# A change to a kernel

A Trainium2 kernel in raw Bass. Each change is traced through the code before it is run; then its result is given, and at the end why.

## The inputs

The reference program's inputs, by name, type and shape:

~~~text
r_item_emb_d128: float32 [2048, 128]
r_item_id: int32 [2048]
r_likes_level: int32 [2048]
r_views_level: int32 [2048]
r_item_seq: int32 [2048, 50]
L0_rec_item_table: float32 [91718, 128]
L0_rec_cate_table: float32 [11, 128]
L0_rec_mm_w: float32 [128, 128]
L0_rec_mm_b: float32 [128]
L0_rec_mm_ln_g: float32 [128]
L0_rec_mm_ln_b: float32 [128]
L0_rec_aw1: float32 [512, 64]
L0_rec_ab1: float32 [64]
L0_rec_aw2: float32 [64, 1]
L0_rec_ab2: float32 [1]
L0_rec_se_w1: float32 [5, 2]
L0_rec_se_b1: float32 [2]
L0_rec_se_w2: float32 [2, 5]
L0_rec_se_b2: float32 [5]
L0_rec_bil_W: float32 [4, 128, 128]
L0_rec_cross_K: float32 [2, 1920, 1920]
L0_rec_cross_bias: float32 [2, 1920]
L0_rec_w1: float32 [1920, 512]
L0_rec_b1: float32 [512]
L0_rec_ln1g: float32 [512]
L0_rec_ln1b: float32 [512]
L0_rec_w2: float32 [512, 256]
L0_rec_b2: float32 [256]
L0_rec_ln2g: float32 [256]
L0_rec_ln2b: float32 [256]
L0_rec_w3: float32 [256, 1]
L0_rec_b3: float32 [1]
~~~

## The kernel

This version passes the check below. Parts that the changes do not touch are left out, as marked.

~~~python
from contextlib import ExitStack
import concourse.bass as bass
from concourse import mybir
ALU = mybir.AluOpType
ACT = mybir.ActivationFunctionType
AX = mybir.AxisListType
F32 = mybir.dt.float32
F32R = mybir.dt.float32r
I32 = mybir.dt.int32
P = 128
EMB = 128
SEQ = 50
HID = 64
FIELDS = 5
FEATS = FIELDS + FIELDS * (FIELDS - 1) // 2
TILES = (4, 4, 4, 4)
CHUNKS = len(TILES)
BASE = tuple(sum(TILES[:c]) for c in range(CHUNKS))
TPC = max(TILES)
NB = TPC * P
GRP = 10
SUB = 5
NG = SEQ // GRP
KG = 5
# ... lines 25 to 32 stand in the diff
LEAST = -3.0e38
MASKED = -1.0e9
DMA = 16
ROWS = {}
_at = 0
for _name, _n in (("mm_b", EMB), ("mm_g", EMB), ("mm_lb", EMB), ("ab1", HID), ("aw2", HID), ("b1", H1),
                  ("b2", H2), ("se_w1", 2 * FIELDS), ("se_b1", 2), ("se_w2", 2 * FIELDS), ("se_b2", FIELDS),
                  ("ab2", 1), ("b3", 1)):
    ROWS[_name] = (_at, _at + _n)
    _at += _n
NROWS = _at
IMG_ROWS = ROWS["ab1"][0]
COLS = {}
_at = 0
for _name, _n in (("g1", 4), ("lb1", 4), ("g2", 2), ("lb2", 2), ("w3", 2), ("cb", 2 * FEATS), ("ab1t", 1), ("aw2h", 2)):
    COLS[_name] = (_at, _at + _n)
    _at += _n
NCOLS = _at
BLOCKS = 2 * FEATS * UNITS
STREAM = BLOCKS + FEATS
STEPS = 2 * FEATS
GROUP_STEPS = {
    4: [[1 + 6 * j + g for g in range(NG)] for j in range(4)],
    3: [[1 + 8 * j + g + g // 3 for g in range(NG)] for j in range(3)],
    2: [[1 + 12 * j + 2 * g for g in range(NG)] for j in range(2)],
}
class Step:
    def __init__(self, chunk, k):
        self.chunk, self.k = chunk, k
        self.layer, self.n = (None, None) if chunk is None else divmod(k, FEATS)
# ... lines 63 to 65 left out
        self.fc = TILES[chunk - 1] if chunk else 0
def make_plan():
    lead = 3
    open_steps = lead + NG * TILES[0] + 5
# ... lines 70 to 73 left out
    for j in range(TILES[0]):
        where.append([lead + NG * j + g for g in range(NG)])
    for c in range(1, CHUNKS):
        at = open_steps + STEPS * (c - 1)
        where += [[at + k for k in ks] for ks in GROUP_STEPS[TILES[c]]]
    for t, ks in enumerate(where):
# ... lines 80 to 85 left out
        if t >= SBUFS:
            assert max(s - 5, 0) > where[t - SBUFS][-1] + 4
    return plan[:open_steps], [plan[open_steps + STEPS * c:open_steps + STEPS * (c + 1)] for c in range(CHUNKS)]
LOADS = ((0, 8), (8, FEATS))
SPLITS = {4: (0, 1), 5: (2, 3), 6: (4,), 7: (5,), 8: (6,), 9: (7,), 10: (8, 9), 11: (10,), 12: (11,), 13: (12,), 14: (13,)}
def link(eng, sem, ins):
    ins.then_inc(sem, 1)
    eng.wait_ge(sem, 1).then_inc(sem, -1)
def build(nc, idx_d, table_d, cate_d, embT_d, rows_d, cols_d, mmw_d, aw1_d, bil_d, kx_d, w1_d, w2_d, out_d, ntiles):
    assert sum(TILES) == ntiles
    with ExitStack() as ctx:
        def sb(name, shape, dt=F32):
            return ctx.enter_context(nc.sbuf_tensor(name, shape, dt))
        def ps(name, shape):
            return ctx.enter_context(nc.psum_tensor(name, shape, F32))
        def sem(name):
            return ctx.enter_context(nc.semaphore(name))
        dnn_d = nc.dram_tensor("dnn_scratch", (ntiles, P, FEATS, P), F32, kind="Internal").ap()
        img_d = nc.dram_tensor("img_scratch", (ntiles, P, EMB), F32, kind="Internal").ap()
        xps = ps("xps", [P, BANKS + 1, 512])
        FCB = BANKS
        mps = xps[:, FCB, :]
        aps = ps("aps", [P, 2 * 512])
        tps = aps[:, 0:SUB * P]
        gps = aps[:, SUB * P:(SUB + 1) * P]
# ... lines 111 to 129 stand in the diff
        hidT = sb("hidT", [P, SUB * P])
        idx_all = sb("idx_all", [P, ntiles, SEQ + 3], I32)
        S = sb("S", [P, SBUFS, FIELDS, EMB])
        tT = sb("tT", [P, 2, P])
        negT = sb("negT", [P, 2, P])
        keep = sb("keep", [P, 2, SEQ])
        mbias = sb("mbias", [P, 2, SEQ])
        sc = sb("sc", [P, NG, GRP])
        pw = sb("pw", [P, GRP])
        nmax = sb("nmax", [P, NG])
        corr = sb("corr", [P, NG])
        gsum = sb("gsum", [P, NG])
        rsum = sb("rsum", [P, NG])
        tiny = sb("tiny", [P, 35])
        cb = tiny[:, 0:2]
        avec = tiny[:, 2:3]
        aconst = tiny[:, 3:4]
        gmax = tiny[:, 4:5]
        rinv = tiny[:, 6:7]
        eps = tiny[:, 8:9]
        se2 = tiny[:, 17:19]
        z5 = tiny[:, 19:24]
        g5 = tiny[:, 24:29]
        fstats = tiny[:, 29:35]
        acc = sb("acc", [P, 2, EMB])
        hist = sb("hist", [P, EMB])
        tgt = sb("tgt", [P, EMB])
        fmv = sb("fmv", [P, TPC, 2])
        fsd = sb("fsd", [P, TPC])
        frstd = sb("frstd", [P, TPC])
        se10 = sb("se10", [P, 2 * FIELDS])
        dn = sb("dn", [P, TPC * H1 // P, P])
        h1 = dn[:].rearrange("p f b -> p (f b)").rearrange("p (t n) -> p t n", t=TPC)
        def h1_T(j):
            return h1[:, j, :].rearrange("p (k b) -> p k b", b=P)
        def h2(j):
            return h1[:, j, 0:H2]
        def pairs(T):
            return [range(2 * q, min(2 * q + 2, T)) for q in range((T + 1) // 2)]
        def g2T(js, k):
            return h1[:, js[0]:js[-1] + 1, H2 + k * P:H2 + (k + 1) * P]
        logits = sb("logits", [P, ntiles])
        probs = sb("probs", [P, ntiles])
        ident = sb("ident", [P, P])
        rows = sb("rows", [P, NROWS - IMG_ROWS])
        cols = sb("cols", [P, NCOLS])
        A3 = sb("A3", [P, HID])
        A02 = sb("A02", [P, 2 * HID])
# ... lines 178 to 184 stand in the diff
        img_mv = eT[:, 1, 6 * ntiles:8 * ntiles].rearrange("p (t s) -> p t s", s=2)
        img_sd = eT[:, 1, 8 * ntiles:9 * ntiles]
        def row(name):
            a, b = ROWS[name]
            return rows[:, a - IMG_ROWS:b - IMG_ROWS]
        def col(name, k, n=1):
            a, _ = COLS[name]
            return cols[:, a + k:a + k + n]
        consts_in = sem("consts_in")
        late_in = sem("late_in")
        consts_ok = sem("consts_ok")
        ident_ok = sem("ident_ok")
        ident_z = sem("ident_z")
        idx_in = sem("idx_in")
        img_in = sem("img_in")
        img_mm = sem("img_mm")
        img_var = sem("img_var")
        img_sd_ready = sem("img_sd_ready")
        img_norm = sem("img_norm")
        img_gelu = sem("img_gelu")
        img_stored = sem("img_stored")
        img_landed = [sem(f"img_landed{i}") for i in range(SBUFS)]
        act_done = sem("act_done")
        dve_done = sem("dve_done")
        raw_landed = [sem(f"raw_landed{i}") for i in range(WRING)]
# ... lines 210 to 213 left out
        hi_done = sem("hi_done")
        w_ready = sem("w_ready")
        x_ready = sem("x_ready")
# ... lines 217 to 220 left out
        xhi_done = sem("xhi_done")
# ... lines 222 to 237 left out
        scaled = sem("scaled")
# ... lines 239 to 250 left out
        se_ready = sem("se_ready")
        seT_ready = sem("seT_ready")
        dn_full = sem("dn_full")
        h1n_ready = sem("h1n_ready")
        fT_ready = sem("fT_ready")
        g_ready = sem("g_ready")
        fmm_ready = sem("fmm_ready")
        h2n_ready = sem("h2n_ready")
        logits_ready = sem("logits_ready")
        lexp_ready = sem("lexp_ready")
        probs_ready = sem("probs_ready")
        probsT_ready = sem("probsT_ready")
        res_ready = sem("res_ready")
        out_stored = sem("out_stored")
        NCONST = 4
        opening, chunks = make_plan()
        TOTAL = CHUNKS * STREAM
        def width(w):
            return KG * P if w % STREAM < BLOCKS else H1
        def raw_slot(w):
            return w % WRING
        def split_slot(w):
            return w % RING
        def span(c):
# ... lines 275 to 280 stand in the diff
        @block.sync
        def _(sp):
            sp.dma_start(idx_all[:], idx_d).then_inc(idx_in, DMA)
            sp.dma_start(dn[:].rearrange("p f b -> p (f b)"), embT_d).then_inc(img_in, DMA)
            sp.dma_start(mmw, mmw_d).then_inc(img_in, DMA)
            sp.dma_start(img_rows.rearrange("p q n -> p (q n)"), rows_d[:, 0:IMG_ROWS]).then_inc(img_in, DMA)
            sp.dma_start(rows[:], rows_d[:, IMG_ROWS:NROWS]).then_inc(consts_in, DMA)
            sp.dma_start(cols[:], cols_d).then_inc(consts_in, DMA)
            sp.dma_start(aw1, aw1_d.rearrange("(q p) n -> p q n", p=P)).then_inc(consts_in, DMA)
            sp.dma_start(bil[:], bil_d.rearrange("i d e -> d i e")).then_inc(late_in, DMA)
            sp.dma_start(w2[:], w2_d.rearrange("(k p) n -> p k n", p=P)).then_inc(late_in, DMA)
            for w in range(TOTAL):
                if w >= WRING:
                    sp.wait_ge(w_free, 1).then_inc(w_free, -1)
                b = w % STREAM
                src = kx_d[b] if b < BLOCKS else w1_d[(b - BLOCKS) * P:(b - BLOCKS + 1) * P, :]
                sp.dma_start(raw[:, raw_slot(w), 0:width(w)], src).then_inc(raw_landed[raw_slot(w)], DMA)
            sp.wait_ge(res_ready, 1).then_inc(res_ready, -1)
            sp.dma_start(out_d, tgt[0:ntiles, :]).then_inc(out_stored, DMA)
            sp.wait_ge(out_stored, DMA)
        @block.gpsimd
        def _(pool):
            nc.gpsimd.memset(ident[:], 0.0).then_inc(ident_z, 1)
            pool.wait_ge(ident_z, 1).then_inc(ident_z, -1)
# ... lines 305 to 328 left out
        def _(pe):
            mm = nc.tensor.matmul
            def images():
                pe.wait_ge(img_in, 3 * DMA)
                for t in range(ntiles):
                    last = mm(xps[:, t // 4, (t % 4) * P:(t % 4 + 1) * P], dn[:, t, :], mmw, start=True, stop=True)
# ... lines 335 to 349 left out
            def hidden():
                pe.wait_ge(te_ready, 1).then_inc(te_ready, -1)
                for a, b in ((0, 512), (512, SUB * P)):
                    if a:
                        pe.wait_ge(hscore_free, 1).then_inc(hscore_free, -1)
                    for u in range(2):
                        last = mm(hsum[u * HID:(u + 1) * HID, a:b], A12[:], eT[:, u, a:b], start=True, stop=False)
                    if b == SUB * P:
                        last.then_inc(eT_free, 2)
                    for u in range(2):
                        last = mm(hsum[u * HID:(u + 1) * HID, a:b], A3[:], teT[:, u, a:b], start=False, stop=True)
                last.then_inc(h_ready, 1)
            def score():
                pe.wait_ge(hid_ready, 1).then_inc(hid_ready, -1)
                for s in range(SUB):
                    last = mm(hscore[:, 2 * s:2 * s + 2], hidT[:, s * P:(s + 1) * P], col("aw2h", 0, 2), start=True, stop=True)
# ... lines 366 to 384 left out
            def products(c, layer, n, kg):
                Xh, Xl = (X0h, X0l) if layer == 0 else (X1h, X1l)
                T = TILES[c]
                out = by_tile(xps[:, n % BANKS, :], c)
                if kg == 0:
                    pe.wait_ge(bank_free, 1).then_inc(bank_free, -1)
                w = c * STREAM + (layer * FEATS + n) * UNITS + kg
                low = raw_slot(w)
                pe.wait_ge(w_ready, 1).then_inc(w_ready, -1)
                for i in range(KG):
                    k = kg * KG + i
                    if n == 0:
                        pe.wait_ge(x_ready, 1).then_inc(x_ready, -1)
                    wh, wl = Wh[:, split_slot(w), i * P:(i + 1) * P], Wl[:, low, i * P:(i + 1) * P]
                    m0 = mm(out, wh, Xh[:, 0:T, k, :], start=(k == 0), stop=False)
                    m1 = mm(out, wh, Xl[:, 0:T, k, :], start=False, stop=False)
                    m2 = mm(out, wl, Xh[:, 0:T, k, :], start=False, stop=(k == FEATS - 1))
                    if i == 0:
                        m0.then_inc(split_free, 1)
                        if c and layer == 0 and n == 0 and kg == 0:
# ... lines 405 to 409 left out
            def w1_products(c):
                T = TILES[c]
                assert T > 1
                tiles = [b for b in (0, 1, 3, 2) if b < T]
                for k in range(FEATS):
                    pe.wait_ge(w_ready, 1).then_inc(w_ready, -1)
                    pe.wait_ge(x_ready, 1).then_inc(x_ready, -1)
                    w = c * STREAM + BLOCKS + k
                    s, low = split_slot(w), raw_slot(w)
                    for b in tiles:
                        if k == 0 and b < BANKS:
# ... lines 421 to 423 left out
                        out = xps[:, b, :]
                        xh, xl = X0h[:, b, k, :], X0l[:, b, k, :]
# ... lines 426 to 437 left out
                for b in range(T, BANKS):
                    pe.wait_ge(bank_free, 1).then_inc(bank_free, -1)
            def fc_turn1(j, bank=FCB):
# ... lines 441 to 443 left out
                for k in range(H1 // P):
                    last = nc.tensor.transpose(xps[:, bank, k * P:(k + 1) * P], h1[:, j, k * P:(k + 1) * P], ident[:])
                last.then_inc(fT_ready, 1)
            def fc_w2(j, bank=FCB):
# ... lines 448 to 450 left out
                for k in range(H1 // P):
                    last = mm(xps[:, bank, 0:H2], h1_T(j)[:, k, :], w2[:, k, :], start=(k == 0), stop=(k == H1 // P - 1))
                last.then_inc(fmm_ready, 1)
            def fc_turn2(js, bank=FCB):
# ... lines 455 to 457 left out
                for k in range(H2 // P):
                    for i, j in enumerate(js):
                        at = (len(js) * k + i) * P
                        last = nc.tensor.transpose(xps[:, bank, at:at + P], h2(j)[:, k * P:(k + 1) * P], ident[:])
                last.then_inc(fT_ready, 1)
            def fc_w3(T):
                pe.wait_ge(g_ready, len(pairs(T))).then_inc(g_ready, -len(pairs(T)))
                pe.wait_ge(bank4_free, 1).then_inc(bank4_free, -1)
                for j in range(T):
                    for k in range(H2 // P):
                        last = mm(mps[:, j:j + 1], g2T([j], k)[:, 0, :], col("w3", k), start=(k == 0),
# ... lines 469 to 486 left out
            def step(p):
                T, k = p.fc, p.k
                products(p.chunk, p.layer, p.n, 0)
# ... lines 490 to 503 left out
                products(p.chunk, p.layer, p.n, 1)
# ... lines 505 to 508 left out
                products(p.chunk, p.layer, p.n, 2)
# ... lines 510 to 528 left out
            T = TILES[-1]
# ... lines 530 to 539 left out
            nc.tensor.transpose(xps[0:ntiles, FCB, 0:P], probs[:, :], ident[:]).then_inc(probsT_ready, 1)
        @block.scalar
        def _(act):
            af = nc.scalar.activation
            def done(ins):
                link(act, act_done, ins)
            def images():
                act.wait_ge(img_var, 1).then_inc(img_var, -1)
                af(img_sd, img_mv[:, :, 1], ACT.Sqrt, bias=eps[:]).then_inc(img_sd_ready, 1)
                act.wait_ge(img_norm, 1).then_inc(img_norm, -1)
                flat = dn[:].rearrange("p t n -> p (t n)")
                af(flat, flat, ACT.Gelu).then_inc(img_gelu, 1)
# ... lines 552 to 557 left out
            def copy_eT(u, swing=None):
                act.wait_ge(tp_ready, 1).then_inc(tp_ready, -1)
                act.wait_ge(eT_free, 1).then_inc(eT_free, -1)
                if swing is not None:
                    done(af(tT[:, swing % 2, :], gps, ACT.Copy))
                    act.sem_inc(tT_ready, 1)
                done(af(eT[:, u, :], tps, ACT.Copy))
                act.sem_inc(tp_free, 1)
                act.sem_inc(eT_ready, 1)
            def copy_tT(t):
                act.wait_ge(tp_ready, 1).then_inc(tp_ready, -1)
                done(af(tT[:, t % 2, :], gps, ACT.Copy))
                act.sem_inc(tp_free, 1)
                act.sem_inc(tT_ready, 1)
            def exps(g):
                act.wait_ge(sc_ready, 1).then_inc(sc_ready, -1)
                if g:
                    af(corr[:, g:g + 1], nmax[:, g - 1:g], ACT.Exp, scale=-1.0, bias=nmax[:, g:g + 1])
                done(af(pw[:], sc[:, g, :], ACT.Exp, bias=nmax[:, g:g + 1], accum_out=gsum[:, g:g + 1]))
                act.sem_inc(p_ready, 1)
            def weigh(g):
                for s in range(GRP):
                    x = e[:, g * GRP + s, :]
                    last = af(x, x, ACT.Copy, scale=pw[:, s:s + 1])
                last.then_inc(weighed, 1)
            def tail_gate():
                act.wait_ge(gate_ready, 1).then_inc(gate_ready, -1)
                af(g5[:], g5[:], ACT.Exp, scale=-1.0).then_inc(gexp_ready, 1)
            def tail_copy(t):
                if 0 < t <= TILES[0]:
                    act.wait_ge(dn_free, 1).then_inc(dn_free, -1)
                elif t:
                    act.wait_ge(dnn_stored, DMA * (t - TILES[0]))
                act.wait_ge(tp_ready, 1).then_inc(tp_ready, -1)
                done(af(dn[:, 0:FIELDS, :].rearrange("p s b -> p (s b)"), tps, ACT.Copy))
                act.sem_inc(tp_free, 1)
                act.sem_inc(S_free, 1)
                act.sem_inc(seT_ready, 1)
            def tail_store(t):
                act.wait_ge(dn_full, 1).then_inc(dn_full, -1)
                act.dma_start(dnn_d[t], dn[:, 0:FEATS, :]).then_inc(dnn_stored, DMA)
            def tail_hi(j):
                act.wait_ge(dn_full, 1).then_inc(dn_full, -1)
                af(X0h[:, j, :, :], dn[:, 0:FEATS, :], ACT.Copy).then_inc(hi_done, 1)
# ... lines 602 to 615 stand in the diff
                    if k == a:
# ... lines 617 to 627 stand in the diff
            def fc_gelu1(j, bank=FCB):
                act.wait_ge(fT_ready, 1).then_inc(fT_ready, -1)
                for k in range(H1 // P):
                    last = af(h1_T(j)[:, k, :], xps[:, bank, k * P:(k + 1) * P], ACT.Gelu, scale=col("g1", k), bias=col("lb1", k))
                done(last)
                if bank == FCB:
                    act.sem_inc(bank4_free, 1)
                act.sem_inc(g_ready, 1)
            def fc_gelu2(js, bank=FCB):
                act.wait_ge(fT_ready, 1).then_inc(fT_ready, -1)
                n = len(js)
                for k in range(H2 // P):
                    last = af(g2T(js, k), xps[:, bank, n * k * P:n * (k + 1) * P].rearrange("p (t b) -> p t b", t=n),
                              ACT.Gelu, scale=col("g2", k), bias=col("lb2", k))
                done(last)
                if bank == FCB:
# ... lines 644 to 651 stand in the diff
                if p.summed:
                    exps(p.summed[1])
                    weigh(p.summed[1])
                if p.gate is not None:
                    tail_gate()
                if p.lift is not None:
                    tail_copy(p.lift)
                if p.grp:
                    copy_eT(0)
                    copy_eT(1, p.swing)
                elif p.swing is not None:
                    copy_tT(p.swing)
                if p.pair is not None:
                    tail_hi(p.pair)
            def step(p):
                c, k, T = p.chunk, p.k, p.fc
                if c and k == 0:
                    r_hi(c, FEATS - 1)
                unit(c, 3 * k)
                if p.fetch is not None:
                    head_fetch(p.fetch)
                if p.summed:
                    exps(p.summed[1])
                    weigh(p.summed[1])
                if p.n or p.layer:
                    x_hi(*((c, p.layer, p.n - 1) if p.n else (c, 0, FEATS - 1)))
# ... lines 678 to 690 left out
                if p.pair is not None:
                    tail_store(p.pair)
                if p.grp:
                    copy_eT(1, p.swing)
                elif p.swing is not None:
                    copy_tT(p.swing)
                unit(c, 3 * k + 2)
                if T and k in (1, T + 2):
                    fc_sd(T)
            def w1_stage(c):
                for k in range(FEATS):
                    unit(c, BLOCKS + k)
                    if k == 0:
                        x_hi(c, 1, FEATS - 1)
                    if c + 1 < CHUNKS:
                        if k == 0:
                            rows_load(c + 1)
                        for r in SPLITS.get(k, ()):
                            r_hi(c + 1, r)
            act.sem_inc(S_free, SBUFS)
            act.sem_inc(tp_free, 1)
            act.sem_inc(eT_free, 2)
            act.wait_ge(consts_ok, 1).then_inc(consts_ok, -1)
            images()
# ... lines 715 to 722 stand in the diff
                w1_stage(c)
            T = TILES[-1]
            fc_sd(T)
            for j in range(T):
                fc_gelu1(j, j)
            fc_sd(T)
            for q, js in enumerate(pairs(T)):
                fc_gelu2(js, q)
            act.wait_ge(logits_ready, 1).then_inc(logits_ready, -1)
            af(probs[:], logits[:], ACT.Exp, scale=-1.0).then_inc(lexp_ready, 1)
        @block.vector
        def _(dve):
            v = nc.vector
            def done(ins):
                link(dve, dve_done, ins)
            def images():
                dve.wait_ge(img_mm, 1).then_inc(img_mm, -1)
                psum = xps[:].rearrange("p k n -> p (k n)").rearrange("p (t n) -> p t n", n=EMB)
                def wide(q):
                    return img_rows[:, q:q + 1, :].to_broadcast([P, ntiles, EMB])
                done(v.tensor_tensor(dn[:], psum, wide(0), ALU.add))
                for t in range(ntiles):
                    last = v.bn_stats(img_stats[:, t, :], dn[:, t, :])
                done(last)
# ... lines 747 to 751 left out
                for t in range(ntiles):
                    last = v.tensor_scalar(dn[:, t, :], dn[:, t, :], img_mv[:, t, 0:1], img_sd[:, t:t + 1],
                                           ALU.subtract, ALU.mult)
                done(last)
                done(v.tensor_tensor(dn[:], dn[:], wide(1), ALU.mult))
                v.tensor_tensor(dn[:], dn[:], wide(2), ALU.add).then_inc(img_norm, 1)
            def head_aim(t):
# ... lines 759 to 761 left out
                done(v.tensor_tensor(tgt[:], S[:, b, 2, :], S[:, b, 3, :], ALU.add))
                dve.sem_inc(tgt_ready, 1)
                done(v.tensor_scalar(keep[:, par, :], idx_all[:, t, 0:SEQ], 0.0, None, ALU.not_equal))
                done(v.tensor_scalar(mbias[:, par, :], idx_all[:, t, 0:SEQ], 0.0, MASKED, ALU.is_equal, ALU.mult))
            def head_neg(t):
                par = t % 2
                dve.wait_ge(m_ready, 1).then_inc(m_ready, -1)
                done(v.tensor_scalar(negT[:, par, :], mps[:, P:2 * P], col("ab1t", 0), -1.0, ALU.add, ALU.mult))
                done(v.tensor_scalar(cb[:, par:par + 1], mps[:, 2 * P:2 * P + 1], aconst[:], None, ALU.add))
                dve.sem_inc(bank4_free, 1)
            def times_target(t):
                par = t % 2
                dve.wait_ge(eT_ready, 2).then_inc(eT_ready, -2)
                v.tensor_tensor(teT[:].rearrange("p u (s b) -> p (u s) b", b=P), eT[:].rearrange("p u (s b) -> p (u s) b", b=P),
                                tT[:, par:par + 1, :].to_broadcast([P, GRP, P]), ALU.mult).then_inc(te_ready, 1)
# ... lines 777 to 781 left out
            def softmax_max(t, g):
# ... lines 783 to 785 left out
                done(v.scalar_tensor_tensor(out=sc[:, g, :], in0=hscore, scalar=cb[:, par:par + 1], in1=keep[:, par, k],
                                            op0=ALU.add, op1=ALU.mult))
                dve.sem_inc(hscore_free, 1)
                done(v.tensor_tensor(sc[:, g, :], sc[:, g, :], mbias[:, par, k], ALU.add))
                done(v.tensor_reduce(gmax[:], sc[:, g, :], AX.X, ALU.max))
                before = nmax[:, g - 1:g] if g else -LEAST
                v.tensor_scalar(nmax[:, g:g + 1], gmax[:], -1.0, before, ALU.mult, ALU.min).then_inc(sc_ready, 1)
            def softmax_sum(g):
# ... lines 794 to 796 left out
                else:
                    done(v.scalar_tensor_tensor(out=rsum[:, g:g + 1], in0=rsum[:, g - 1:g], scalar=corr[:, g:g + 1],
                                                in1=gsum[:, g:g + 1], op0=ALU.mult, op1=ALU.add))
                if g == NG - 1:
                    done(v.reciprocal(rinv[:], rsum[:, g:g + 1]))
            def history(t, g):
# ... lines 803 to 806 left out
                done(v.tensor_reduce(hist[:] if g else acc[:, par, :], x, AX.X, ALU.add))
                dve.sem_inc(e_free, 1)
                if g:
                    done(v.scalar_tensor_tensor(out=acc[:, par, :], in0=acc[:, par, :], scalar=corr[:, g:g + 1],
                                                in1=hist[:], op0=ALU.mult, op1=ALU.add))
            def tail_fold(t):
                b = t % SBUFS
                done(v.tensor_scalar(S[:, b, 4, :], acc[:, t % 2, :], rinv[:], None, ALU.mult))
                done(v.tensor_reduce(z5[:], S[:, b, :, :], AX.X, ALU.add))
                w1v = row("se_w1").rearrange("p (j f) -> p j f", j=2)
                done(v.scalar_tensor_tensor(out=se10[:].rearrange("p (j f) -> p j f", j=2),
                                            in0=z5[:].rearrange("p (o f) -> p o f", o=1).to_broadcast([P, 2, FIELDS]),
                                            scalar=1.0 / EMB, in1=w1v, op0=ALU.mult, op1=ALU.mult))
                done(v.tensor_reduce(se2[:], se10[:].rearrange("p (j f) -> p j f", j=2), AX.X, ALU.add))
                done(v.tensor_tensor(se2[:], se2[:], row("se_b1"), ALU.add))
                done(v.tensor_scalar(se2[:], se2[:], 0.0, None, ALU.max))
                w2v = row("se_w2").rearrange("p (f j) -> p f j", j=2)
                done(v.tensor_tensor(se10[:].rearrange("p (f j) -> p f j", j=2),
                                     se2[:].rearrange("p (o j) -> p o j", o=1).to_broadcast([P, FIELDS, 2]), w2v, ALU.mult))
                done(v.tensor_reduce(g5[:], se10[:].rearrange("p (f j) -> p f j", j=2), AX.X, ALU.add))
                done(v.tensor_tensor(g5[:], g5[:], row("se_b2"), ALU.add))
                dve.sem_inc(gate_ready, 1)
            def tail_gate_apply(t):
                b = t % SBUFS
                dve.wait_ge(gexp_ready, 1).then_inc(gexp_ready, -1)
                done(v.tensor_scalar(g5[:], g5[:], 1.0, None, ALU.add))
                done(v.reciprocal(g5[:], g5[:]))
                done(v.tensor_tensor(S[:, b, :, :], S[:, b, :, :],
                                     g5[:].rearrange("p (f o) -> p f o", o=1).to_broadcast([P, FIELDS, EMB]), ALU.mult))
                dve.sem_inc(se_ready, 1)
            def tail_pairs():
                dve.wait_ge(m_ready, 1).then_inc(m_ready, -1)
                at = FIELDS
                for i in range(4):
                    n = FIELDS - 1 - i
                    v.tensor_tensor(dn[:, at:at + n, :], dn[:, i + 1:FIELDS, :],
                                    mps[:, i * P:(i + 1) * P].rearrange("p (o b) -> p o b", o=1).to_broadcast([P, n, P]),
                                    ALU.mult).then_inc(dve_done, 1)
                    at += n
                dve.wait_ge(dve_done, 4).then_inc(dve_done, -4)
                dve.sem_inc(bank4_free, 1)
                dve.sem_inc(dn_full, 1)
            def tail_lo(j):
                dve.wait_ge(hi_done, 1).then_inc(hi_done, -1)
                hi = X0h[:, j, :, :].bitcast(F32)
                done(v.tensor_tensor(X0l[:, j, :, :], dn[:, 0:FEATS, :], hi, ALU.subtract))
                dve.sem_inc(dn_free, 1)
            def w_lo(w):
                rs, slot, n = raw_slot(w), split_slot(w), width(w)
                dve.wait_ge(hi_done, 1).then_inc(hi_done, -1)
                v.tensor_tensor(Wl[:, rs, 0:n], raw[:, rs, 0:n], Wh[:, slot, 0:n].bitcast(F32),
                                ALU.subtract).then_inc(lo_done, 1)
            def w_out():
                dve.wait_ge(lo_done, 1).then_inc(lo_done, -1)
                dve.sem_inc(w_ready, 1)
# ... lines 862 to 881 stand in the diff
                    done(v.tensor_tensor(xn, xn, X1h[:, 0:T, n, :].bitcast(F32), ALU.add))
                    done(v.tensor_tensor(xn, xn, X1l[:, 0:T, n, :].bitcast(F32), ALU.add))
                dve.sem_inc(xnew_ready, 1)
                if layer == 1 and n == FEATS - 1 and c + 1 < CHUNKS:
                    dve.sem_inc(x1_free, 1)
            def x_lo(c, layer, n):
# ... lines 888 to 899 stand in the diff
                done(v.bn_aggr(fmv[:, j, :], fstats[:]))
            def fc_rstd(T):
                dve.wait_ge(fsd_ready, 1).then_inc(fsd_ready, -1)
                done(v.reciprocal(frstd[:, 0:T], fsd[:, 0:T]))
            def fc_norm(j, x):
                return v.tensor_scalar(x, x, fmv[:, j, 0:1], frstd[:, j:j + 1], ALU.subtract, ALU.mult)
            def fc_norms1(T):
                fc_rstd(T)
                for j in range(T):
                    fc_norm(j, h1[:, j, :]).then_inc(h1n_ready, 1)
            def fc_bias2(j, bank=FCB):
                dve.wait_ge(fmm_ready, 1).then_inc(fmm_ready, -1)
                done(v.tensor_tensor(h2(j), xps[:, bank, 0:H2], row("b2"), ALU.add))
                if bank == FCB:
                    dve.sem_inc(bank4_free, 1)
            def fc_norms2(T):
                fc_rstd(T)
                for js in pairs(T):
                    if len(js) > 1:
                        done(fc_norm(js[0], h2(js[0])))
                    fc_norm(js[-1], h2(js[-1])).then_inc(h2n_ready, 1)
            def fc_logits(c):
                dve.wait_ge(fmm_ready, 1).then_inc(fmm_ready, -1)
                done(v.tensor_scalar(logits[:, BASE[c]:BASE[c] + TILES[c]], mps[:, 0:TILES[c]], row("b3"), None, ALU.add))
                dve.sem_inc(bank4_free, 1)
            def h1_bias(b):
                done(v.tensor_tensor(h1[:, b, :], xps[:, b, :], row("b1"), ALU.add))
                dve.sem_inc(bank_free if b < BANKS else bank4_free, 1)
            def h1_rest(c):
                dve.wait_ge(mm_done, 1).then_inc(mm_done, -1)
                for b in range(1, TILES[c]):
                    h1_bias(b)
                if TILES[c] < BANKS:
                    dve.sem_inc(bank_free, BANKS - TILES[c])
            def opening_step(p):
                if p.neg is not None:
                    head_neg(p.neg)
                if p.summed:
                    softmax_max(*p.summed)
                if p.open:
                    hidden_max(p.open[0])
                if p.summed:
                    history(*p.summed)
                if p.pair is not None:
                    tail_pairs()
                if p.grp:
                    times_target(p.grp[0])
                if p.gate is not None:
                    tail_gate_apply(p.gate)
                if p.fold is not None:
                    tail_fold(p.fold)
                if p.aim is not None:
                    head_aim(p.aim)
                if p.pair is not None:
                    tail_lo(p.pair)
            def step(p):
                c, k, T = p.chunk, p.k, p.fc
                prev = (c, p.layer, p.n - 1) if p.n else (c, 0, FEATS - 1) if p.layer else None
# ... lines 958 to 964 stand in the diff
                    h1_rest(c - 1)
                unit(c, 3 * k)
                if prev:
                    x_scale(*prev)
                unit_out(c, 3 * k)
                if T and 3 <= k < T + 3:
                    fc_bias2(k - 3)
                if p.neg is not None:
                    head_neg(p.neg)
                if prev:
                    x_end(*prev)
                if T and k == T + 2:
                    fc_stats(T - 1, h2(T - 1))
                    dve.sem_inc(fvar_ready, 1)
                if p.open:
                    hidden_max(p.open[0])
                if p.summed:
                    history(*p.summed)
                unit(c, 3 * k + 1)
                if prev:
                    x_lo(*prev)
                unit_out(c, 3 * k + 1)
                if T and k == T + 5:
                    fc_logits(c - 1)
                if p.pair is not None:
                    tail_pairs()
                if p.grp:
                    times_target(p.grp[0])
                unit(c, 3 * k + 2)
                unit_out(c, 3 * k + 2)
                if p.gate is not None:
                    tail_gate_apply(p.gate)
                if p.fold is not None:
                    tail_fold(p.fold)
                if p.aim is not None:
                    head_aim(p.aim)
                if T and k == 0:
                    for j in range(T):
                        fc_stats(j, h1[:, j, :])
                    dve.sem_inc(fvar_ready, 1)
                if T and k == 1:
                    fc_norms1(T)
                if T and 3 <= k < T + 2:
                    fc_stats(k - 3, h2(k - 3))
                if T and k == T + 2:
                    fc_norms2(T)
# ... lines 1011 to 1017 stand in the diff
                        dve.wait_ge(mm_done, 1).then_inc(mm_done, -1)
                        h1_bias(0)
                    unit(c, BLOCKS + k)
                    unit_out(c, BLOCKS + k)
                    if k == 0:
                        x_lo(c, 1, FEATS - 1)
                    if c + 1 < CHUNKS:
                        for r in SPLITS.get(k, ()):
                            r_lo(c + 1, r)
            dve.sem_inc(bank_free, BANKS)
            dve.sem_inc(bank4_free, 1)
            dve.sem_inc(hscore_free, 1)
            done(v.memset(eps[:], EPS))
# ... lines 1031 to 1037 stand in the diff
            done(v.tensor_reduce(aconst[:], part, AX.X, ALU.add))
            done(v.tensor_tensor(aconst[:], aconst[:], row("ab2"), ALU.add))
            done(v.tensor_copy(A3[:], aw1[:, 3, :]))
            done(v.tensor_tensor(A12[:], aw1[:, 1, :], aw1[:, 2, :], ALU.subtract))
            done(v.tensor_scalar(col("cb", 0, FEATS), col("cb", 0, FEATS), 1.0, None, ALU.add))
            dve.sem_inc(consts_ok, 2)
            dve.wait_ge(idx_in, DMA)
            images()
# ... lines 1046 to 1052 stand in the diff
            for c in range(CHUNKS):
                for p in chunks[c]:
                    step(p)
                w1_stage(c)
            c, T = CHUNKS - 1, TILES[-1]
            fc_stats(0, h1[:, 0, :])
            dve.wait_ge(mm_done, 1).then_inc(mm_done, -1)
            for j in range(1, T):
                h1_bias(j)
                fc_stats(j, h1[:, j, :])
            if T < BANKS:
                dve.sem_inc(bank_free, BANKS - T)
            dve.sem_inc(fvar_ready, 1)
            fc_norms1(T)
            for j in range(T):
                fc_bias2(j, j)
                fc_stats(j, h2(j))
            dve.sem_inc(fvar_ready, 1)
            fc_norms2(T)
            fc_logits(c)
            dve.sem_inc(logits_ready, 1)
            dve.wait_ge(lexp_ready, 1).then_inc(lexp_ready, -1)
            done(v.tensor_scalar(probs[:], probs[:], 1.0, None, ALU.add))
            done(v.reciprocal(probs[:], probs[:]))
            dve.sem_inc(probs_ready, 1)
            dve.wait_ge(probsT_ready, 1).then_inc(probsT_ready, -1)
            done(v.tensor_copy(tgt[0:ntiles, :], xps[0:ntiles, FCB, 0:P]))
            dve.sem_inc(res_ready, 1)
def kernel(**inputs):
    import numpy as np
    import concourse.bacc as bacc
    from concourse.bass_utils import run_bass_kernel_spmd as run
    x = {k.removeprefix("L0_rec_"): np.asarray(a) for k, a in inputs.items()}
    batch = x["r_item_seq"].shape[0]
    tiles = batch // P
    def column(name):
        return x[name].reshape(-1, 1)
    idx = np.concatenate([x["r_item_seq"], column("r_item_id"), column("r_likes_level"), column("r_views_level")], axis=1)
    rows = {"mm_b": x["mm_b"], "mm_g": x["mm_ln_g"], "mm_lb": x["mm_ln_b"], "ab1": x["ab1"], "aw2": x["aw2"], "b1": x["b1"],
            "b2": x["b2"], "se_w1": x["se_w1"].T, "se_b1": x["se_b1"], "se_w2": x["se_w2"].T, "se_b2": x["se_b2"],
            "ab2": x["ab2"], "b3": x["b3"]}
    blank = np.zeros(HID, np.float32)
    cols = {"g1": x["ln1g"], "lb1": x["ln1b"], "g2": x["ln2g"], "lb2": x["ln2b"], "w3": x["w3"], "cb": x["cross_bias"],
            "ab1t": np.tile(x["ab1"], 2), "aw2h": np.concatenate([x["aw2"].reshape(-1), blank, blank, x["aw2"].reshape(-1)])}
    host = {
        "idx": idx.reshape(tiles, P, SEQ + 3).transpose(1, 0, 2),
        "item_table": x["item_table"],
        "cate_table": x["cate_table"],
        "embT": x["r_item_emb_d128"].T,
        "rows": np.broadcast_to(np.concatenate([rows[k].reshape(-1) for k in ROWS]), (P, NROWS)),
        "cols": np.concatenate([cols[k].reshape(-1, P).T for k in COLS], axis=1),
        "mm_w": x["mm_w"],
        "aw1": x["aw1"],
        "bil_W": x["bil_W"],
        "cross_K": x["cross_K"].reshape(2, UNITS, KG, P, FEATS, P).transpose(0, 4, 1, 3, 2, 5)
                   .reshape(2 * FEATS * UNITS, P, KG * P),
# ... lines 1109 to 1115 stand in the diff
        arrays[f"in_{name}"] = a
        args.append(nc.dram_tensor(f"in_{name}", a.shape, mybir.dt.from_np(a.dtype), kind="ExternalInput").ap())
    out = nc.dram_tensor("out_probs", (tiles, P), F32, kind="ExternalOutput").ap()
    build(nc, *args, out, tiles)
    r = run(nc, [arrays], core_ids=[0])
    return r.results[0]["out_probs"].reshape(batch)
~~~

## The check

Each version is built for the chip and then run in the instruction-level simulator with its race detector on. The run must end, and the outputs must be finite and agree with the reference within bounds. A version can fail by a data race, a semaphore race, a deadlock, NaN or inf, wrong values, a read of memory that it has not written, or a refusal by the build. The simulator fills memory that was never written with NaN and refuses most reads of bytes that still belong to an earlier tile.

## Change 1, to the kernel above

~~~diff
--- before.py
+++ after.py
@@ -25,8 +25,9 @@
 UNITS = FEATS // KG
 H1 = 512
 H2 = 256
-RING = 3
-WRING = 5
+RING = 4
+WRING = 6
+LOOK = RING - 1
 SBUFS = 3
 BANKS = 3
 EPS = 1e-5
@@ -111,19 +112,19 @@
         hps = ps("hps", [P, 2 * 512])
         hsum = hps[:, 0:SUB * P]
         hscore = hps[:, SUB * P:SUB * P + GRP]
-        xraw_at = -(-nc.sbuf_base // 32) * 32
-        xraw = sb("xraw", [P, TPC, FEATS, P])
-        assert nc.sbuf_base == xraw_at + 4 * TPC * FEATS * P
-        X1l = nc.alloc_sbuf_tensor_at("X1l", [P, TPC, FEATS, P], F32R, offset=xraw_at)
+        x_at = -(-nc.sbuf_base // 32) * 32
+        x1f = sb("x1f", [P, TPC, FEATS, P])
+        x0f = sb("x0f", [P, TPC, FEATS, P])
+        assert nc.sbuf_base == x_at + 8 * TPC * FEATS * P
+        X1l = nc.alloc_sbuf_tensor_at("X1l", [P, TPC, FEATS, P], F32R, offset=x_at)
+        X0l = nc.alloc_sbuf_tensor_at("X0l", [P, TPC, FEATS, P], F32R, offset=x_at + 4 * TPC * FEATS * P)
         X0h = sb("X0h", [P, TPC, FEATS, P], F32R)
-        X0l = sb("X0l", [P, TPC, FEATS, P], F32R)
         X1h = sb("X1h", [P, TPC, FEATS, P], F32R)
         raw_at = -(-nc.sbuf_base // 32) * 32
         raw = sb("raw", [P, WRING, KG * P])
         assert nc.sbuf_base == raw_at + 4 * WRING * KG * P
         Wl = nc.alloc_sbuf_tensor_at("Wl", [P, WRING, KG * P], F32R, offset=raw_at)
         Wh = sb("Wh", [P, RING, KG * P], F32R)
-        xnew = sb("xnew", [P, NB])
         e = sb("e", [P, NG * GRP, EMB])
         eT = sb("eT", [P, 2, SUB * P])
         teT = sb("teT", [P, 2, SUB * P])
@@ -178,7 +179,7 @@
         A12 = sb("A12", [P, HID])
         bil = sb("bil", [P, 4, EMB])
         w2 = sb("w2", [P, H1 // P, H2])
-        aw1 = xnew[:, 0:4 * HID].rearrange("p (q n) -> p q n", q=4)
+        aw1 = x1f[:, 0, 0:2, :].rearrange("p f b -> p (f b)").rearrange("p (q n) -> p q n", q=4)
         img_rows = eT[:, 0, 0:IMG_ROWS].rearrange("p (q n) -> p q n", q=3)
         mmw = eT[:, 0, IMG_ROWS:IMG_ROWS + EMB]
         img_stats = eT[:, 1, 0:6 * ntiles].rearrange("p (t s) -> p t s", s=6)
@@ -275,6 +276,8 @@
             return TILES[c] * P
         def by_tile(x, c):
             return x.rearrange("p (t b) -> p t b", b=P)[:, 0:TILES[c], :]
+        def fresh(c, layer, n):
+            return (x1f, x0f)[layer][:, 0:TILES[c], n, :]
         def e_sub(g, u, s):
             return e[:, g * GRP + 2 * s + u, :]
         block = ctx.enter_context(nc.Block())
@@ -602,14 +605,14 @@
             def w_hi(w):
                 rs, n = raw_slot(w), width(w)
                 act.wait_ge(raw_landed[rs], DMA).then_inc(raw_landed[rs], -DMA)
-                if w > 1:
+                if w >= LOOK:
                     act.wait_ge(split_free, 1).then_inc(split_free, -1)
                 af(Wh[:, split_slot(w), 0:n], raw[:, rs, 0:n], ACT.Copy).then_inc(hi_done, 1)
             def rows_load(c):
                 act.wait_ge(x1_free, 1).then_inc(x1_free, -1)
                 act.wait_ge(dnn_stored, DMA * (BASE[c] + TILES[c] - TILES[0]))
                 for i, (a, b) in enumerate(LOADS):
-                    act.dma_start(xraw[:, 0:TILES[c], a:b, :],
+                    act.dma_start(x1f[:, 0:TILES[c], a:b, :],
                                   dnn_d[BASE[c]:BASE[c] + TILES[c], :, a:b, :].rearrange("t p f b -> p t f b")).then_inc(rows_landed[i], DMA)
             def r_hi(c, k):
                 for i, (a, _) in enumerate(LOADS):
@@ -617,11 +620,11 @@
                         act.wait_ge(rows_landed[i], c * DMA)
                 act.wait_ge(x0_free, 1).then_inc(x0_free, -1)
                 T = TILES[c]
-                af(X0h[:, 0:T, k, :], xraw[:, 0:T, k, :], ACT.Copy).then_inc(hi_done, 1)
+                af(X0h[:, 0:T, k, :], x1f[:, 0:T, k, :], ACT.Copy).then_inc(hi_done, 1)
             def x_hi(c, layer, n):
                 act.wait_ge(xnew_ready, 1).then_inc(xnew_ready, -1)
                 Xh = X1h if layer == 0 else X0h
-                af(Xh[:, 0:TILES[c], n, :], by_tile(xnew[:], c), ACT.Copy).then_inc(xhi_done, 1)
+                af(Xh[:, 0:TILES[c], n, :], fresh(c, layer, n), ACT.Copy).then_inc(xhi_done, 1)
             def fc_sd(T):
                 act.wait_ge(fvar_ready, 1).then_inc(fvar_ready, -1)
                 af(fsd[:, 0:T], fmv[:, 0:T, 1], ACT.Sqrt, bias=eps[:]).then_inc(fsd_ready, 1)
@@ -644,8 +647,8 @@
                     act.sem_inc(bank4_free, 1)
                 act.sem_inc(g_ready, 1)
             def unit(c, b):
-                if c * STREAM + b + 2 < TOTAL:
-                    w_hi(c * STREAM + b + 2)
+                if c * STREAM + b + LOOK < TOTAL:
+                    w_hi(c * STREAM + b + LOOK)
             def opening_step(p):
                 if p.fetch is not None:
                     head_fetch(p.fetch)
@@ -715,8 +718,8 @@
             for p in opening:
                 opening_step(p)
                 if p.k == 6:
-                    w_hi(0)
-                    w_hi(1)
+                    for w in range(LOOK):
+                        w_hi(w)
             for c in range(CHUNKS):
                 for p in chunks[c]:
                     step(p)
@@ -862,20 +865,19 @@
             def r_lo(c, k):
                 T = TILES[c]
                 dve.wait_ge(hi_done, 1).then_inc(hi_done, -1)
-                v.tensor_tensor(X0l[:, 0:T, k, :], xraw[:, 0:T, k, :], X0h[:, 0:T, k, :].bitcast(F32),
+                v.tensor_tensor(X0l[:, 0:T, k, :], x1f[:, 0:T, k, :], X0h[:, 0:T, k, :].bitcast(F32),
                                 ALU.subtract).then_inc(x_ready, 1)
-            def x_sum(c, n):
+            def x_sum(c, layer, n):
                 T = TILES[c]
-                v.tensor_tensor(by_tile(xnew[:], c), X0h[:, 0:T, n, :].bitcast(F32), X0l[:, 0:T, n, :].bitcast(F32),
+                v.tensor_tensor(fresh(c, layer, n), X0h[:, 0:T, n, :].bitcast(F32), X0l[:, 0:T, n, :].bitcast(F32),
                                 ALU.add).then_inc(sum_done, 1)
             def x_scale(c, layer, n):
-                nb = span(c)
                 dve.wait_ge(sum_done, 1).then_inc(sum_done, -1)
                 dve.wait_ge(mm_done, 1).then_inc(mm_done, -1)
-                v.scalar_tensor_tensor(out=xnew[:, 0:nb], in0=xps[:, n % BANKS, 0:nb], scalar=col("cb", layer * FEATS + n),
-                                       in1=xnew[:, 0:nb], op0=ALU.add, op1=ALU.mult).then_inc(scaled, 1)
+                v.scalar_tensor_tensor(out=fresh(c, layer, n), in0=by_tile(xps[:, n % BANKS, :], c), scalar=col("cb", layer * FEATS + n),
+                                       in1=fresh(c, layer, n), op0=ALU.add, op1=ALU.mult).then_inc(scaled, 1)
             def x_end(c, layer, n):
-                T, xn = TILES[c], by_tile(xnew[:], c)
+                T, xn = TILES[c], fresh(c, layer, n)
                 dve.wait_ge(scaled, 1).then_inc(scaled, -1)
                 dve.sem_inc(bank_free, 1)
                 if layer == 1:
@@ -888,12 +890,12 @@
                 T = TILES[c]
                 Xh, Xl = (X1h, X1l) if layer == 0 else (X0h, X0l)
                 dve.wait_ge(xhi_done, 1).then_inc(xhi_done, -1)
-                v.tensor_tensor(Xl[:, 0:T, n, :], by_tile(xnew[:], c), Xh[:, 0:T, n, :].bitcast(F32), ALU.subtract).then_inc(x_ready, 1)
+                v.tensor_tensor(Xl[:, 0:T, n, :], fresh(c, layer, n), Xh[:, 0:T, n, :].bitcast(F32), ALU.subtract).then_inc(x_ready, 1)
             def unit(c, b):
-                if c * STREAM + b + 2 < TOTAL:
-                    w_lo(c * STREAM + b + 2)
+                if c * STREAM + b + LOOK < TOTAL:
+                    w_lo(c * STREAM + b + LOOK)
             def unit_out(c, b):
-                if c * STREAM + b + 2 < TOTAL:
+                if c * STREAM + b + LOOK < TOTAL:
                     w_out()
             def fc_stats(j, x):
                 done(v.bn_stats(fstats[:], x))
@@ -958,7 +960,7 @@
                 if c and k == 0:
                     r_lo(c, FEATS - 1)
                 if prev:
-                    x_sum(c, prev[2])
+                    x_sum(*prev)
                 if p.summed:
                     softmax_max(*p.summed)
                 if T and k == 0:
@@ -1011,7 +1013,7 @@
             def w1_stage(c):
                 for k in range(FEATS):
                     if k == 0:
-                        x_sum(c, FEATS - 1)
+                        x_sum(c, 1, FEATS - 1)
                         x_scale(c, 1, FEATS - 1)
                         x_end(c, 1, FEATS - 1)
                     if k == FEATS - 1:
@@ -1031,7 +1033,7 @@
             dve.wait_ge(consts_in, (NCONST - 1) * DMA)
             done(v.tensor_tensor(A02[:, 0:HID], aw1[:, 0, :], aw1[:, 2, :], ALU.add))
             done(v.tensor_copy(A02[:, HID:2 * HID], A02[:, 0:HID]))
-            part = xnew[:, 4 * HID:5 * HID]
+            part = x1f[:, 0, 2, 0:HID]
             done(v.tensor_tensor(part, A02[:, 0:HID], row("aw2"), ALU.mult))
             done(v.tensor_reduce(avec[:], part, AX.X, ALU.add))
             done(v.tensor_tensor(part, row("ab1"), row("aw2"), ALU.mult))
@@ -1046,7 +1048,7 @@
             for p in opening:
                 opening_step(p)
                 if p.k == 6:
-                    for w in range(2):
+                    for w in range(LOOK):
                         w_lo(w)
                         w_out()
             dve.sem_inc(x_ready, FEATS)
@@ -1109,7 +1111,7 @@
         "w1": x["w1"],
         "w2": x["w2"],
     }
-    nc = bacc.Bacc("TRN2", target_bir_lowering=False, num_devices=1, dynamic_dma_scratch_size=8192)
+    nc = bacc.Bacc("TRN2", target_bir_lowering=False, num_devices=1, dynamic_dma_scratch_size=4096)
     arrays, args = {}, []
     for name, a in host.items():
         a = np.ascontiguousarray(a)
~~~

### Trace

1. The hunks in order.
   - Constants: RING 3→4, WRING 5→6, LOOK=3.
   - Allocation: `x1f` and `x0f` replace `xraw`. X1l is laid over x1f and X0l over x0f, and `xnew` goes.
   - `aw1` moves into `x1f[:, 0, 0:2, :]`.
   - `fresh(c, layer, n)` is new.
   - ACT: the `w_hi` threshold, `rows_load`, `r_hi`, `x_hi`, `unit`, and the opening prefetch.
   - DVE: `r_lo`, `x_sum`, `x_scale`, `x_end`, `x_lo`, `unit`, `unit_out`, the `x_sum` callers, `part`, and the opening prefetch.
   - Host: DMA scratch 8192→4096.

2. Space in bytes per partition.
   - One X array is 4·15·128·4 = 30720, and four allocated (x1f, x0f, X0h, X1h) give 122880, the same count as before.
   - raw 6·2560 = 15360, Wh 4·2560 = 10240, e 25600, eT+teT 10240. Running sum 184320.
   - hidT 2560, idx_all 3392, S 7680, tT+negT 2048, keep+mbias 800, sc and pw with the four [P,5] arrays 320, tiny 140, acc+hist+tgt 2048, fmv/fsd/frstd/se10 104, dn 8192. Sum 211604.
   - logits+probs 128, ident 512, rows 925·4 = 3700, cols 47·4 = 188, A3/A02/A12 1024, bil 2048, w2 4096. Sum 223300.
   - The Trainium skill's SBUF page gives 224 KiB active, 229376. Less 4096 of scratch that leaves 225280, so 1980 are spare; rounding small tensors to 32 costs a few hundred. Before, 220228+8192 = 228420 also fitted. It fits.

3. The assertion `nc.sbuf_base == x_at + 8 * TPC * FEATS * P` gives 8·7680 = 61440 = 2·30720. X0l's offset x_at+30720 is exactly x0f. `raw_at` is computed afterwards in the same way, and 4·6·640 = 15360 agrees.

4. Is 4096 of scratch enough for Pool's gathers? The gather lines are left out. The printed lines show only smaller descriptor space and no count that exceeds it, so a small doubt stays.

5. `aw1` needs 4·64 = 256 floats, and x1f tile 0 features 0..1 are 256 contiguous floats. `part` is feature 2, floats 0..63, disjoint. The printed readers are the constant computations on DVE after `consts_in`; A3, A12 and A02 are copies. The first overwrite of x1f is `x_sum(0, 0, 0)` in chunk 0 step 1, later on DVE. The first `rows_load` comes later still.

6. Split ring. Can ACT overwrite a Wh slot still in use?
   - `m0.then_inc(split_free, 1)` fires at the first matmul of each product unit. The Trainium skill's TensorE page says matmuls complete in program order, so it proves the previous unit is finished.
   - w=3 takes unit 0's increment and writes fresh slot 3. w=4 takes unit 1's, so unit 0 is over, and writes slot 0. w=50 takes unit 47's, so unit 46 is over; 46%4 = 50%4 = 2.
   - The increments in `w1_products` are left out, but their position per unit is unaltered.
   - DVE's own read of Wh slot w precedes `w_ready` for w, hence unit w+1. The ring holds.

7. Raw ring. SP takes its first `w_free` at w=6 for slot 0, the slot of unit 0; before it was w=5, also for unit 0's slot. `Wl` stays in `raw_slot(w)`, and `raw_landed` grows to six entries through WRING. The relation "first increment frees unit 0" carries over.

8. Does the longer lookahead deadlock?
   - `unit(c, b)` now does `w_hi(b+3)`, which takes split_free of unit b. Before, `w_hi(b+2)` also took unit b's.
   - SP must have loaded b+3, needing the free of b-3; before it was b+2-5 = b-3. The dependency is identical.
   - In the opening, units 0, 1, 2 need no split_free, and SP issues loads 0..5 without waiting.
   - At the end, TOTAL = 4·105 = 420. `b + LOOK < TOTAL` guards `unit` on both engines and `unit_out` on DVE, so the last is w=419 on each. No cycle appears.

9. hi_done pairing. ACT issues w_hi 0,1,2 after opening step 6, and DVE issues w_lo 0,1,2 after its step 6. Later ACT calls of r_hi, unit and tail_hi come in the same order as DVE's calls of r_lo, unit and tail_lo. Each `w_lo` is followed by one `w_out`, so lo_done never stacks.

10. Layer 0 sum. `x_sum(c, 0, n)` writes x1f[n] at step n+1. Are raw rows still wanted there? Rows 0..13 were consumed by r_lo in the previous w1_stage, and row 14 at `if c and k == 0: r_lo(c, FEATS - 1)`, before step 1. ACT's reads precede those through hi_done, and `r_hi` waited for both row loads. The old X1l contents were last read by layer 1 of the previous chunk, closed by x1_free before the load.

11. Layer 1 sum. `x_sum(c, 1, n)` now writes x0f[n], which is X0l[n], before taking (1,n)'s mm_done. Could PE still read X0l?
   - Layer 0 products read X0l; layer 1 reads X1h and X1l.
   - The first such write is step 16. DVE took mm_done for (0,14) in `x_scale` at step 15, and every earlier product completed before that.
   - The increment line is left out, but x_scale reads that bank on the strength of it. The last write is for n=14 in w1_stage, and PE reads feature 14 only after x_ready from `x_lo`. This closes.

12. Is X0 lost early? Output n uses only X0[n]: `x_sum` reads X0h[n] and X0l[n] and stores the sum at the same addresses elementwise. Other features stay intact. `x_scale` waits sum_done, `x_end` waits scaled and adds X1h[n], X1l[n], which sit in x1f and are unmodified since step n+1. Then x_hi reads x0f[n] after xnew_ready, and x_lo rewrites X0l[n] after xhi_done. For layer 0 the same chain runs in x1f, leaving X0 intact for layer 1.

13. Next chunk's load. `rows_load` writes x1f after x1_free, raised once `x_end(c,1,14)` is done; it is X1l's last reader. x0f[14] is then still being split, in another buffer. `r_lo(c+1, r)` writes X0l[r] after ACT's x0_free wait and hi_done.

14. Shapes. `by_tile(xps[:, n % BANKS, :], c)` is [128,4,128] and fresh is [128,4,128] with tile step 1920. One PSUM input with one SBUF input and a [P,1] scalar is legal on VectorE. 15 features divide into 3 banks, so bank numbering across layers is sound.

15. PE may now finish a whole step ahead, so mm_done may stand at 2. All its increments come from PE in order, and DVE consumes one each; bank_free still gates banks.

16. Forecast: no fault found. The riskiest access is the early overwrite of X0l by `x_sum(c, 1, n)`, closed by `dve.wait_ge(mm_done, 1)` in step 15's `x_scale`. What remains is the smaller scratch and the unprinted free-signal lines.

Verdict before the run: it passes the check (chance of passing: 87 in 100).

### Result

The version passed the check. It also gave the right result on a Trainium2 chip.

## Why change 1 passed

A near version read memory that it had not written, or went out of bounds:

~~~text
RuntimeError: Attempt to read data for sbuf tensor x0f (id: 7) accessed memory that's potentially conflicting with
  - X0l_50 (line 120, 
~~~

From that version to this one:

~~~diff
--- before.py
+++ after.py
@@ -870,5 +870,5 @@
             def x_sum(c, layer, n):
                 T = TILES[c]
-                v.tensor_tensor(fresh(c, layer, n), X0h[:, 0:T, n, :].bitcast(F32), x0f[:, 0:T, n, :],
+                v.tensor_tensor(fresh(c, layer, n), X0h[:, 0:T, n, :].bitcast(F32), X0l[:, 0:T, n, :].bitcast(F32),
                                 ALU.add).then_inc(sum_done, 1)
             def x_scale(c, layer, n):
@@ -883,5 +883,5 @@
                 if layer == 1:
                     done(v.tensor_tensor(xn, xn, X1h[:, 0:T, n, :].bitcast(F32), ALU.add))
-                    done(v.tensor_tensor(xn, xn, x1f[:, 0:T, n, :], ALU.add))
+                    done(v.tensor_tensor(xn, xn, X1l[:, 0:T, n, :].bitcast(F32), ALU.add))
                 dve.sem_inc(xnew_ready, 1)
                 if layer == 1 and n == FEATS - 1 and c + 1 < CHUNKS:
~~~

The riskiest point is the aliasing: `X0l` lies over `x0f` and `X1l` over `x1f`, so each read must use the name under which those bytes were last written. `r_lo` and `x_lo` write the low parts as `X0l` or `X1l`. Accordingly `x_sum` reads `X0l[:, 0:T, n, :].bitcast(F32)`, and the layer 1 line in `x_end` reads `X1l[:, 0:T, n, :].bitcast(F32)`. The fresh sum goes the other way: `x_sum` and `x_scale` write it through `fresh(c, layer, n)`, and `x_end`, `x_hi` and `x_lo` read it by the same name.

The near version read `x0f[:, 0:T, n, :]` in `x_sum` and `x1f[:, 0:T, n, :]` in `x_end`. Its message names a read of `x0f` against `X0l_50`, which fits the `x_sum` line. No message shows the `x_end` line. The rule comes from the message and the check's description above: most reads through one tensor are refused while the bytes belong to an overlapping one. The bytes would be the same, so harm on a chip is unlikely; not run.

Timing also holds. `x_sum(c, 1, n)` overwrites `X0l` only from step 16, after step 15's `x_scale` took `mm_done` for layer 0, n = 14. The Trainium skill's TensorE page says matmuls complete in program order.

The trace in hindsight. The forecast was right. Steps 10 to 13 decided it by ordering, but none asked whether each read uses the name of the last write, which is what the near version got wrong.
Step 12 is false in "adds X1h[n], X1l[n], which sit in x1f": only `X1l` lies over `x1f`; `X1h` is its own tensor.
Step 5 is false in "A3, A12 and A02 are copies": A3 is, while A12 is a difference and the first half of A02 a sum.
The space total, 223300 bytes with 1980 spare, recounts correctly.
The pass settles the build's acceptance of the space and the 4096 scratch for this run. Steps 4, 6, 7, 11 and 13 leaned on left-out gathers or semaphore increments.

To carry over. When a change lays one tensor over another, follow each byte range through its writes and check that each read uses the name of the last write, as well as checking the semaphore order.
